# A change to a kernel

A Trainium2 kernel in raw Bass. Each change is traced through the code before it is run; then its result is given, and at the end why.

## The inputs

The reference program's inputs, by name, type and shape:

~~~text
L0_attn_x: float32 [16, 256, 128]
L0_attn_Wq: float32 [128, 128]
L0_attn_Wk: float32 [128, 128]
L0_attn_Wv: float32 [128, 128]
L0_attn_Wp: float32 [128, 128]
L0_attn_bp: float32 [128]
L0_attn_conv_w: float32 [128, 3]
L0_attn_conv_b: float32 [128]
L0_ffn_router_w: float32 [128, 8]
L0_ffn_router_b: float32 [8]
L0_ffn_gate_w: float32 [8, 128, 344]
L0_ffn_up_w: float32 [8, 128, 344]
L0_ffn_down_w: float32 [8, 344, 128]
L0_ffn_sh_gate_w: float32 [128, 344]
L0_ffn_sh_up_w: float32 [128, 344]
L0_ffn_sh_down_w: float32 [344, 128]
~~~

## The kernel

This version passes the check below. Parts that the changes do not touch are left out, as marked.

~~~python
from contextlib import ExitStack
import numpy as np
import concourse.bass as bass
from concourse import mybir
F32 = mybir.dt.float32
F32R = mybir.dt.float32r
I32 = mybir.dt.int32
ALU = mybir.AluOpType
ACT = mybir.ActivationFunctionType
AX = mybir.AxisListType
P = 128
BY_ACT = [0, 1, 4, 5]
NORM_VAR = [3, 11]
class Turn:
    def __init__(self, n, k, r, least):
        self.n, self.k, self.r, self.least = n, k, r, least
    def past(self, depth):
        if isinstance(self.n, int):
            return self.n >= depth
        assert self.least >= depth
        return True
def pipeline(eng, total, lag, ring, step, after={}, loop=True, peeled=1, first=0):
    def at(s, r, k, least):
        def turn(d):
            if isinstance(s, int):
                n = s - d
                return Turn(n, n % ring, n // ring, n) if 0 <= n < total else None
            return Turn(s - d, (k - d) % ring, r + (k - d) // ring, least - d)
        return turn
    def alone(steps):
        for s in steps:
            step(at(s, 0, s % ring, s))
            if s in after:
                after[s]()
    alone(range(first, peeled * ring if loop else total))
    if loop:
        with eng.Fori(peeled, total // ring) as r:
            for k in range(ring):
                step(at(r * ring + k, r, k, peeled * ring + k))
        if total - 1 in after:
            after[total - 1]()
    alone(range(total, total + lag))
def first_turn(d=0):
    return Turn(0, 0, 0, 0) if d == 0 else None
class Chain:
    def __init__(self, eng, sem, start=0, hold=None):
        self.eng, self.sem, self.n, self.hold = eng, sem, start, hold
    def link(self, ins):
        self.n = self.n + 1
        ins.then_inc(self.sem, 1)
        self.eng.wait_ge(self.sem, self.n)
        if self.hold is not None:
            self.eng.sem_inc(self.hold, 1)
def build(nc, x, wqT, wkvT, wpT, bp, conv_w, conv_b, router_w, router_b,
          gate_w, up_w, down_w, sh_gate_w, sh_up_w, sh_down_w, out, slots, pair_out):
    B, S, D = x.shape
    NT = B * S // P
    G = 4
    NG = NT // G
    GT = G * P
    BG = GT // S
    TB = S // P
    HEADS = 16
    HD = D // HEADS
    E, _, F = gate_w.shape
    FC = [P, P, F - 2 * P]
    NC = len(FC)
    TILES = NT * 2 + E
    REC = D + 4
    LOW, ROW, HIGH = slice(0, 2 + D), slice(2, 2 + D), slice(2, REC)
    GU = 2 * F
    WCOLS = 2 * GU + NC * 2 * P
    TOK = NT * P
    EPS = 1e-5
    assert D == P and len(FC) == 3 and 0 < FC[2] <= P and TILES % 8 == 0
    with ExitStack() as ctx:
        def sb(name, shape, dt=F32):
            return ctx.enter_context(nc.sbuf_tensor(name, shape, dt))
        def sem(name):
            return ctx.enter_context(nc.semaphore(name))
        acc = sb("acc", [P, NT, D])
        rec = sb("rec", [P, NT, REC])
        xT = sb("xT", [P, NT * P])
        W = sb("W", [P, E + 1, WCOLS], F32R)
# ... lines 85 to 91 left out
        before = sb("before", [P, P])
# ... lines 93 to 106 left out
        tile_ends = sb("tile_ends", [P, 2, TILES])
        tile_expert = sb("tile_expert", [P, TILES], I32)
        slot_lo = sb("slot_lo", [P, NT], I32)
        slot_hi = sb("slot_hi", [P, NT], I32)
        tile_no = sb("tile_no", [P, TILES])
        mv = sb("mv", [P, NT, 2])
        small = sb("small", [P, 14, NT])
        cols = sb("cols", [P, 6, E])
        counts_i = sb("counts_i", [P, 2, E], I32)
        dest = sb("dest", [P, 8], I32)
        wslot = sb("wslot", [P, 8])
        meta = sb("meta", [P, 4, 4])
        def area(base):
# ... lines 120 to 141 left out
        L = take(NT, E)
# ... lines 143 to 149 left out
        first = take(NT, E)
        pos = first
# ... lines 152 to 154 left out
        silu_s = take(NC, GT)
        h_s = take(NC, GT)
        y_s = take(G, D)
        FP = NC * P
# ... lines 159 to 164 left out
        xh_s = take(2, GT)
        xl_s = take(2, GT)
        hh_s = take(2 * NC, GT)
        hl_s = take(2 * NC, GT)
# ... lines 169 to 175 left out
        def w_down(e):
            return W[:, e, 2 * GU:WCOLS].rearrange("p (c w) -> p c w", c=NC)
        PS = ctx.enter_context(nc.psum_tensor("PS", [P, 8, 512], F32))
        y_psum = PS[:, 6:8, :].rearrange("p b (t w) -> p (b t) w", w=2 * P)
# ... lines 180 to 190 left out
        w_split = sem("w_split")
# ... lines 192 to 206 left out
        tiles_ready = sem("tiles_ready")
# ... lines 208 to 228 left out
        proj_added = sem("proj_added")
        sh_xh = sem("sh_xh")
        sh_xl = sem("sh_xl")
        sh_gu_mm = sem("sh_gu_mm")
        sh_silu = sem("sh_silu")
        sh_h = sem("sh_h")
        sh_hh = sem("sh_hh")
        sh_hl = sem("sh_hl")
        sh_y_mm = sem("sh_y_mm")
        sh_y_act = sem("sh_y_act")
        sh_step = sem("sh_step")
        sh_added = sem("sh_added")
        h_clear = sem("h_clear")
# ... lines 242 to 248 left out
        ex_hT_mm = sem("ex_hT_mm")
# ... lines 250 to 268 left out
        N_CONST = 8
        CLEARS = 9
        @block.sync
        def _(sp):
            for g in range(NG):
                sp.dma_start(acc[:, G * g:G * g + G, :], x_rows[:, G * g:G * g + G, :]).then_inc(x_in[g], 16)
            for dst, src in ((router_sb, router_w), (wq_sb, wqT), (wkv_sb, wkvT), (wp_sb, wpT), (cw, conv_w)):
                sp.dma_start(dst[:, :], src).then_inc(consts_in, 16)
            sp.dma_start(cb[:, :], conv_b.unsqueeze(1)).then_inc(consts_in, 16)
            sp.dma_start(rbias[:, :], router_b.partition_broadcast(P)).then_inc(consts_in, 16)
            sp.dma_start(bpb[:, :], bp.partition_broadcast(P)).then_inc(consts_in, 16)
            def load_weights(gate, up, down, k):
                sp.dma_start(stage[:, k, 0:F], gate).then_inc(stage_in[k], 16)
                sp.dma_start(stage[:, k, F:GU], up).then_inc(stage_in[k], 16)
                d = stage[:, k, GU:].rearrange("p (c w) -> p c w", c=NC)
                sp.dma_start(d[:, 0:2, :], down[0:2 * P, :].rearrange("(c p) w -> p c w", p=P)).then_inc(stage_in[k], 16)
                sp.dma_start(d[0:FC[2], 2, :], down[2 * P:F, :]).then_inc(stage_in[k], 16)
            sp.wait_ge(stage_clear, 1)
            load_weights(sh_gate_w, sh_up_w, sh_down_w, 0)
            load_weights(gate_w[0], up_w[0], down_w[0], 1)
            sp.wait_ge(pad_ready, 1)
            def clear_slots(i):
                n = TILES // CLEARS
                sp.dma_start(slot_rows[:, i * n:(i + 1) * n, :],
                             pad[:, :].unsqueeze(1).to_broadcast([P, n, REC])).then_inc(slots_cleared, 16)
            EARLY = CLEARS - (E - 2)
            for i in range(EARLY):
                clear_slots(i)
            for e in range(1, E):
                sp.wait_ge(w_split, e)
                load_weights(gate_w[e], up_w[e], down_w[e], (e + 1) % 2)
                if e >= 2:
                    clear_slots(EARLY + e - 2)
            sp.wait_ge(w_split, E + 1)
            sp.wait_ge(spread, 16 * 2 * NT)
            def xs_load(turn):
                t = turn(0)
                if t.past(2):
                    sp.wait_ge(ex_xT_mm, 4 * t.n - 4)
                    sp.sem_inc(sp_loads, 1)
                    sp.wait_ge(meta_ready, t.n - 1)
                    sp.sem_inc(sp_loads, 1)
                sp.dma_start(xs[:, 4 * t.k:4 * t.k + 4, :],
                             slot_rows[:, bass.ds(t.n * 4, 4), :]).then_inc(xs_in[t.k], 16)
            pipeline(sp, TILES // 4, 0, 2, xs_load)
            for j in range(4):
                sp.wait_ge(y_sent[j], 16 * TILES // 4)
            pair = pair_out.rearrange("(t p) d -> p t d", p=P)
            Q = NT // 4
            for j in range(4):
                sp.dma_start(xT[:, j * Q * P:(j + 1) * Q * P].rearrange("p (t d) -> p t d", d=D),
                             pair[:, j * Q:(j + 1) * Q, :]).then_inc(pair_in[j], 16)
                sp.dma_start(rec[:, j * Q:(j + 1) * Q, ROW],
                             pair[:, NT + j * Q:NT + (j + 1) * Q, :]).then_inc(pair_in[j], 16)
            for j in range(4):
                sp.wait_ge(fin_ready, j + 1)
                sp.dma_start(out_rows[:, j * Q:(j + 1) * Q, :], acc[:, j * Q:(j + 1) * Q, :]).then_inc(stored, 16)
            sp.wait_ge(stored, 64)
        @block.gpsimd
        def _(pool):
# ... lines 329 to 406 left out
            def send_step(turn):
# ... lines 408 to 411 left out
                for j in range(4):
                    if ahead and j == 2:
                        slot_data(ahead)
                    if t:
# ... lines 416 to 418 left out
                        pool.indirect_dma_start(out=pair_out,
                                                out_offset=bass.IndirectOffsetOnAxis(ap=dest[:, k:k + 1], axis=0),
                                                in_=y_buf[:, j, :], in_offset=None).then_inc(y_sent[j], 16)
            pipeline(pool, TILES // 4, 1, 2, send_step)
        @block.tensor
        def _(pe):
# ... lines 425 to 446 left out
            def products(out_ap, left, right):
# ... lines 448 to 450 left out
                return nc.tensor.matmul(out_ap, ll, rh, start=False, stop=True)
            def shared_gate_up(t, chunks):
                pe.wait_ge(sh_xl, t.n + 1)
                for c in chunks:
                    if t.past(1):
                        pe.wait_ge(sh_h, (t.n - 1) * NC + c + 1)
                    for which in range(2):
                        a = which * F + c * P
                        m = products(PS[0:FC[c], NC * which + c, :],
                                     (W[:, E, a:a + FC[c]], W[:, E, GU + a:GU + a + FC[c]]),
                                     (xh_s[:, t.k, :], xl_s[:, t.k, :]))
                    m.then_inc(sh_gu_mm, 1)
            def shared_begins():
                pe.wait_ge(w_split, 1)
                pe.wait_ge(kvm_ready, NG)
                shared_gate_up(first_turn(0), (0,))
            def attention_step(turn):
                if t := turn(0):
                    pe.wait_ge(xr_in[t.k], 16 * (t.r + 1))
                    if t.past(1):
                        pe.wait_ge(q_ready, t.n)
                    nc.tensor.matmul(PS[:, 0, :], wq_sb[:, :], xr[:, t.k, :], start=True, stop=True).then_inc(q_mm, 1)
                if t := turn(1):
                    pe.wait_ge(k_ready, t.n + 1)
                    pe.wait_ge(v_act, t.n + 1)
                    if t.past(1):
                        pe.wait_ge(kvm_ready, t.n)
                    for j in range(G):
                        b, i = j // TB, j % TB
                        m = nc.tensor.matmul(PS[:, 3, b * (D + 1):(b + 1) * (D + 1)], kb[:, t.k * G + j, :],
                                             vb[:, t.k * G + j, :], start=(i == 0), stop=(i == TB - 1))
                    m.then_inc(state_mm, 1)
                if t := turn(0):
                    for j in range(G):
                        m = nc.tensor.matmul(PS[:, 1 + j // 2, (j % 2) * 2 * D:(j % 2 + 1) * 2 * D],
                                             xr[:, t.k, j * P:(j + 1) * P], wkv_sb[:, :], start=True, stop=True)
                    m.then_inc(kv_mm, 1)
                if t := turn(2):
                    pe.wait_ge(attn_ready, t.n + 1)
                    if t.past(1):
                        pe.wait_ge(at_ready, t.n)
                    for j in range(G):
                        m = nc.tensor.transpose(PS[:, 6, j * P:(j + 1) * P], attn[:, j, :], ident[:, :])
                    m.then_inc(atT_mm, 1)
                    if isinstance(t.n, int) and t.n == NG - 1:
                        shared_gate_up(first_turn(0), range(1, NC))
                if t := turn(1):
                    pe.wait_ge(kvm_ready, t.n + 1)
                    pe.wait_ge(q_ready, t.n + 1)
                    if t.past(1):
                        pe.wait_ge(attn_ready, t.n)
                    for j in range(G):
                        w = D + HEADS
                        m = nc.tensor.matmul(PS[:, 4 + j // 2, (j % 2) * w:(j % 2 + 1) * w],
                                             qT[:, t.k, j * P:(j + 1) * P], kvm[:, t.k * BG + j // TB, :],
                                             start=True, stop=True)
                    m.then_inc(num_mm, 1)
                if t := turn(2):
                    pe.wait_ge(at_ready, t.n + 1)
                    if t.past(1):
                        pe.wait_ge(proj_added, t.n)
                    for j in range(G):
                        m = nc.tensor.matmul(PS[:, 7, j * D:(j + 1) * D], atT[:, t.k, j * P:(j + 1) * P], wp_sb[:, :],
                                             start=True, stop=True)
                    m.then_inc(proj_mm, 1)
            pipeline(pe, NG, 2, 2, attention_step, peeled=2,
                     after={0: count_tokens, 1: lambda: pe.wait_ge(counts_read, 1),
                            NG: shared_begins})
            def shared_step(turn):
                if t := turn(1):
                    shared_gate_up(t, range(NC))
                if y := turn(2):
                    pe.wait_ge(sh_hl, y.n * NC + NC)
                    if y.past(1):
                        pe.wait_ge(sh_added, y.n)
                    for j in range(G):
                        m = down(PS[:, 6 + j // 2, (j % 2) * 2 * P:(j % 2 + 1) * 2 * P], w_down(E),
                                 lambda c, h, j=j: (hh_s, hl_s)[h][0:FC[c], y.k * NC + c, j * P:(j + 1) * P])
                    m.then_inc(sh_y_mm, 1)
            def down(out_ap, wd, hidden):
                for c in range(NC):
                    nc.tensor.matmul(out_ap, hidden(c, 0), wd[0:FC[c], c, :], start=(c == 0), stop=False)
                    m = nc.tensor.matmul(out_ap[:, 0:D], hidden(c, 1), wd[0:FC[c], c, 0:P],
                                         start=False, stop=(c == NC - 1))
                return m
            def experts_of(first):
                return list(nc.values_load_multi_w_load_instructions(
                    tile_expert[0:1, bass.ds(first, 4)], engines=(mybir.EngineType.PE,), min_val=0, max_val=E - 1,
                    skip_runtime_bounds_check_because="a count of seven comparisons")[1])
            known = {}
            def expert_step(turn):
                if t := turn(1):
                    if t.k == 7:
                        known.update(enumerate(experts_of(t.n - 3), 4))
                    if t.k % 4 == 0:
                        known.update(enumerate(experts_of(t.n), t.k))
                if t := turn(0):
                    pe.wait_ge(xs_in[t.k // 4], 16 * (t.r + 1))
                    if t.past(1):
                        pe.wait_ge(ex_xl, t.n)
                    else:
                        pe.wait_ge(sh_h, NG * NC)
                    nc.tensor.transpose(PS[:, 4, 0:P], xs[:, t.k, ROW],
                                        ident[:, :]).then_inc(ex_xT_mm, 1)
                if t := turn(1):
                    w = W[:, bass.ds(known[t.k], 1), 0:2 * GU].rearrange("p e w -> p (e w)")
                    pe.wait_ge(ex_xl, t.n + 1)
                    if t.past(2):
                        pe.wait_ge(ex_h, t.n - 1)
                    p = t.k % 2
                    g, u = PS[:, p, 0:F], PS[:, 2 + p, 0:F]
                    nc.tensor.matmul(g, xh_e[:, p, :], w[:, 0:F], start=True, stop=False)
                    nc.tensor.matmul(g, xh_e[:, p, :], w[:, GU:GU + F], start=False, stop=False)
                    nc.tensor.matmul(u, xh_e[:, p, :], w[:, F:GU], start=True, stop=False)
                    nc.tensor.matmul(u, xh_e[:, p, :], w[:, GU + F:2 * GU], start=False, stop=False)
                    nc.tensor.matmul(g, xl_e[:, p, :], w[:, 0:F], start=False, stop=True)
                    nc.tensor.matmul(u, xl_e[:, p, :], w[:, F:GU], start=False, stop=True).then_inc(ex_gu_mm, 1)
                if t := turn(2):
                    pe.wait_ge(ex_h, t.n + 1)
                    if t.past(2):
                        pe.wait_ge(ex_hl, t.n - 1)
                    p = t.k % 2
                    for c in range(NC):
                        m = nc.tensor.transpose(PS[:, 6 + p, c * P:(c + 1) * P], h_e[:, p, c * P:(c + 1) * P], ident[:, :])
                    m.then_inc(ex_hT_mm, 1)
                if t := turn(3):
                    wd = W[:, bass.ds(known[t.k], 1), 2 * GU:WCOLS].rearrange("p e (c w) -> p (e c) w", c=NC)
                    pe.wait_ge(ex_hl, t.n + 1)
                    if t.past(1):
                        pe.wait_ge(ex_y, t.n)
                    p = t.k % 2
                    down(PS[:, 5, 0:2 * P], wd,
                         lambda c, h, p=p: (hh_e, hl_e)[h][0:FC[c], p, c * P:(c + 1) * P]).then_inc(ex_y_mm, 1)
            pipeline(pe, NG, 2, 2, shared_step, peeled=2, first=2,
                     after={NG: lambda: expert_step(first_turn)})
            pe.wait_ge(tiles_ready, 1)
            pe.wait_ge(w_split, E + 1)
            pe.wait_ge(h_clear, 1)
            pipeline(pe, TILES, 3, 8, expert_step, first=1)
        @block.scalar
        def _(act):
            def high_parts(turns):
                for n in turns:
                    act.wait_ge(stage_in[n % 2], 64 * (n // 2 + 1))
                    e = (n - 1) % (E + 1)
                    nc.scalar.copy(W[:, e, 0:GU], stage[:, n % 2, 0:GU])
                    nc.scalar.copy(w_down(e)[:, :, 0:P],
                                   stage[:, n % 2, GU:].rearrange("p (c w) -> p c w", c=NC)).then_inc(w_high_act, 1)
            def root(h):
                half = slice(h * NT // 2, (h + 1) * NT // 2)
                act.wait_ge(ln_step, NORM_VAR[h])
                nc.scalar.activation(small[:, 1, half], small[:, 0, half], ACT.Sqrt).then_inc(std_ready, 1)
            def norm_step(turn):
                t = turn(0)
                act.wait_ge(xT_mm, t.n + 1)
                nc.scalar.copy(xT[:, t.n * GT:(t.n + 1) * GT], PS[:, t.k, :]).then_inc(xT_out, 1)
            root(0)
            pipeline(act, NG, 0, 2, norm_step, loop=False,
# ... lines 609 to 613 left out
            def second_exponentials():
                act.wait_ge(shifted, 2)
                nc.scalar.activation(small[:, 5, :], small[:, 5, :], ACT.Exp).then_inc(exp_ready, 1)
                high_parts(BY_ACT[3:])
            def attention_step(turn):
                if t := turn(0):
                    act.dma_start(xr[:, t.k, :], xT[:, bass.ds(t.n * GT, GT)]).then_inc(xr_in[t.k], 16)
                if t := turn(1):
                    act.wait_ge(q_mm, t.n + 1)
                    if t.past(2):
                        act.wait_ge(num_mm, t.n - 1)
                    nc.scalar.activation(qT[:, t.k, :], PS[:, 0, :], ACT.Relu, scale=-1.0).then_inc(act_step, 1)
                    act.wait_ge(act_step, 2 * t.n + 1)
                    nc.scalar.activation(qT[:, t.k, :], qT[:, t.k, :], ACT.Exp, scale=-1.0).then_inc(q_act, 1)
                    act.wait_ge(kv_mm, t.n + 1)
                    if t.past(2):
                        act.wait_ge(state_mm, t.n - 1)
                    kk = kb[:, t.k * G:(t.k + 1) * G, :]
                    nc.scalar.activation(kk, kv_psum[:, :, 0:D], ACT.Relu, scale=-1.0).then_inc(act_step, 1)
                    nc.scalar.copy(vb[:, t.k * G:(t.k + 1) * G, 0:D], kv_psum[:, :, D:2 * D]).then_inc(v_act, 1)
                    act.wait_ge(act_step, 2 * t.n + 2)
                    nc.scalar.activation(kk, kk, ACT.Exp, scale=-1.0).then_inc(k_act, 1)
                if t := turn(1):
                    if t.past(2):
                        act.wait_ge(at_ready, t.n - 1)
                        act.sem_inc(act_holds, 1)
                    nc.scalar.activation(loc[:, t.k, :], xT[:, bass.ds(t.n * GT, GT)], ACT.Identity,
                                         bias=cb[:, 0:1], scale=cw[:, 1:2]).then_inc(loc_act, 1)
            act.wait_ge(xT_out, NG)
            pipeline(act, NG, 1, 2, attention_step, peeled=2,
                     after={0: first_exponentials, 1: second_exponentials})
            def shared_step(turn):
                if t := turn(3):
                    act.wait_ge(sh_y_mm, t.n + 1)
                    if t.past(1):
                        act.wait_ge(sh_added, t.n)
                    nc.scalar.copy(y_s, y_psum[:, :, P:2 * P]).then_inc(sh_y_act, 1)
                gu = turn(1)
                for c in range(NC + 1):
                    if gu and c < NC:
                        act.wait_ge(sh_gu_mm, gu.n * NC + c + 1)
                        if gu.past(1):
                            act.wait_ge(sh_h, (gu.n - 1) * NC + c + 1)
                        nc.scalar.activation(silu_s[0:FC[c], c, :], PS[0:FC[c], c, :], ACT.Silu).then_inc(sh_silu, 1)
                    if gu and c > 0:
                        act.wait_ge(sh_h, gu.n * NC + c)
                        if gu.past(2):
                            act.wait_ge(sh_y_mm, gu.n - 1)
                        f = FC[c - 1]
                        nc.scalar.copy(hh_s[0:f, gu.k * NC + c - 1, :], h_s[0:f, c - 1, :]).then_inc(sh_hh, 1)
                    if c == 0 and (t := turn(0)):
                        if t.past(2):
                            act.wait_ge(sh_gu_mm, NC * (t.n - 1))
                        nc.scalar.copy(xh_s[:, t.k, :], xT[:, bass.ds(t.n * GT, GT)]).then_inc(sh_xh, 1)
            def expert_step(turn):
                if t := turn(0):
                    act.wait_ge(ex_xT_mm, t.n + 1)
                    if t.past(2):
                        act.wait_ge(ex_gu_mm, t.n - 1)
                    p = t.k % 2
                    nc.scalar.copy(xh_e[:, p, :], PS[:, 4, 0:P]).then_inc(ex_xh, 1)
                if t := turn(1):
                    p = t.k % 2
                    act.wait_ge(ex_gu_mm, t.n + 1)
                    if t.past(2):
                        act.wait_ge(ex_h, t.n - 1)
                    nc.scalar.activation(silu_e[:, p, :], PS[:, p, 0:F], ACT.Silu).then_inc(ex_silu, 1)
                if t := turn(2):
                    p = t.k % 2
                    act.wait_ge(ex_hT_mm, t.n + 1)
                    if t.past(2):
                        act.wait_ge(ex_y_mm, t.n - 1)
                    nc.scalar.copy(hh_e[:, p, :], PS[:, 6 + p, 0:FP]).then_inc(ex_hh, 1)
                if t := turn(3):
                    p = t.k % 2
                    act.wait_ge(ex_y_mm, t.n + 1)
                    act.wait_ge(meta_ready, 2 * t.r + t.k // 4 + 1)
                    if t.past(2):
                        act.wait_ge(ex_y, t.n - 1)
                    nc.scalar.activation(y_half[:, p, :], PS[:, 5, P:2 * P], ACT.Copy,
                                         scale=wslot[:, t.k:t.k + 1]).then_inc(ex_y_act, 1)
            shared_step(first_turn)
            act.wait_ge(num_mm, NG)
            pipeline(act, NG, 3, 2, shared_step, peeled=2, first=1,
                     after={NG: lambda: expert_step(first_turn)})
            pipeline(act, TILES, 3, 8, expert_step, first=1)
        @block.vector
        def _(dve):
            V = nc.vector
            c = Chain(dve, ln_step)
            for h in range(2):
                half = slice(h * NT // 2, (h + 1) * NT // 2)
# ... lines 706 to 726 left out
                        m.then_inc(xn_ready, 1)
            c = Chain(dve, rt_step)
            def by_token(v):
                return v.unsqueeze(2).to_broadcast([P, NT, E])
            def by_expert(v):
                return v.unsqueeze(1).to_broadcast([P, NT, E])
            (m1, i1, m2, i2, ssum, e2, p1, p2, t1, t2, w1, w2, hi, lo) = (small[:, i, :] for i in range(14))
            dve.wait_ge(masks_ready, 1)
            dve.wait_ge(consts_in, 16 * N_CONST)
            dve.wait_ge(logits_mm, NG)
            c.link(V.tensor_tensor(L, PS[:, 4, 0:NT * E].rearrange("p (t e) -> p t e", e=E), by_expert(rbias[:, :]), ALU.add))
            c.link(V.tensor_reduce(m1, L, AX.X, ALU.max))
            V.tensor_tensor(ex, L, by_token(m1), ALU.subtract).then_inc(shifted, 1)
            def largest(values, m, i, mask):
                c.link(V.tensor_tensor(tmp, values, by_token(m), ALU.is_equal))
# ... lines 742 to 746 left out
            c.link(V.tensor_reduce(m2, L2, AX.X, ALU.max))
            V.tensor_tensor(e2, m2, m1, ALU.subtract).then_inc(shifted, 1)
            largest(L2, m2, i2, second)
            V.tensor_tensor(chosen, first, second, ALU.add).then_inc(chosen_ready, 1)
            n_tiles, ends, base = cols[:, 0, :], cols[:, 1, :], cols[:, 2, :]
            def experts_tiles():
                dve.wait_ge(exp_ready, 1)
                V.tensor_reduce(ssum, ex, AX.X, ALU.add)
                dve.wait_ge(counts_mm, 1)
                V.tensor_copy(totals, PS[:, 6, NT * E:2 * NT * E].rearrange("p (t e) -> p e t", e=E))
                V.tensor_copy(pos, PS[:, 6, 0:NT * E].rearrange("p (t e) -> p t e", e=E)).then_inc(counts_read, 1)
                dve.wait_ge(counts_read, 1)
                flat = "p e t -> p (e t)"
# ... lines 760 to 765 left out
                c.link(V.tensor_tensor_scan(ends, ones[:, 0:E], n_tiles, 0.0, ALU.mult, ALU.add))
            def pairs_slots():
                c.link(V.tensor_tensor(base, ends, n_tiles, ALU.subtract))
                c.link(V.tensor_scalar(base, base, float(P), None, ALU.mult))
                c.link(V.tensor_tensor(upto, upto, totals, ALU.subtract))
                c.link(V.tensor_tensor(upto, upto, base.unsqueeze(2).to_broadcast([P, E, NT]), ALU.add))
                c.link(V.tensor_tensor(pos, pos, upto.rearrange("p e t -> p t e"), ALU.add))
                c.link(V.tensor_tensor(pos, pos, chosen, ALU.mult))
                dve.wait_ge(bias_added, 1)
            def lower_and_higher():
                c.link(V.tensor_reduce(hi, pos, AX.X, ALU.max))
                c.link(V.tensor_reduce(lo, pos, AX.X, ALU.add))
                c.link(V.tensor_tensor(lo, lo, hi, ALU.subtract))
                V.tensor_scalar(slot_hi[:, :], hi, float(REC // 2), 1.0, ALU.mult, ALU.add)
                V.tensor_scalar(slot_lo[:, :], lo, float(REC // 2), None, ALU.mult)
                dve.wait_ge(exp_ready, 2)
                c.link(V.reciprocal(p1, ssum))
                c.link(V.tensor_tensor(p2, e2, p1, ALU.mult))
            def weights():
                c.link(V.scalar_tensor_tensor(t1, p1, 1e-20, p2, ALU.add, ALU.add))
                c.link(V.reciprocal(t2, t1))
                c.link(V.tensor_tensor(w1, p1, t2, ALU.mult))
                c.link(V.tensor_tensor(w2, p2, t2, ALU.mult))
                c.link(V.tensor_tensor(t1, i1, i2, ALU.is_lt))
                c.link(V.tensor_tensor(t2, i1, i2, ALU.is_gt))
                c.link(V.tensor_tensor(p1, w1, t1, ALU.mult))
                c.link(V.tensor_tensor(p2, w2, t2, ALU.mult))
                c.link(V.tensor_tensor(rec[:, :, 1], p1, p2, ALU.add))
                c.link(V.tensor_tensor(p1, w1, t2, ALU.mult))
                c.link(V.tensor_tensor(p2, w2, t1, ALU.mult))
                V.tensor_tensor(rec[:, :, REC - 1], p1, p2, ALU.add).then_inc(routed, 1)
            num_psum = [PS[:, 4 + b, 0:2 * (D + HEADS)].rearrange("p (t w) -> p t w", t=2) for b in range(2)]
            seq = "p (b s) -> p b s"
            def attention_step(turn):
                if t := turn(1):
                    dve.wait_ge(state_mm, t.n + 1)
                    if t.past(2):
                        dve.wait_ge(num_mm, t.n - 1)
                    st = PS[:, 3, 0:BG * (D + 1)].rearrange("p (b w) -> p b w", b=BG)
                    km = kvm[:, t.k * BG:(t.k + 1) * BG, :]
                    V.tensor_tensor(km[:, :, 0:D], st[:, :, 0:D], head_block[:, :, :].rearrange("p h d -> p (h d)")
                                    .unsqueeze(1).to_broadcast([P, BG, D]), ALU.mult)
                    V.tensor_tensor(km[:, :, D:D + HEADS], st[:, :, D:D + 1].to_broadcast([P, BG, HEADS]),
                                    head_rows[:, :].unsqueeze(1).to_broadcast([P, BG, HEADS]), ALU.mult).then_inc(kvm_ready, 1)
                if t := turn(0):
                    dve.wait_ge(q_act, t.n + 1)
                    V.scalar_tensor_tensor(qT[:, t.k, :], PS[:, 0, :], 0.0, qT[:, t.k, :],
                                           ALU.max, ALU.add).then_inc(q_ready, 1)
                if t := turn(2):
                    dve.wait_ge(atT_mm, t.n + 1)
                    dve.wait_ge(loc_ready, t.n + 1)
                    if t.past(2):
                        dve.wait_ge(proj_mm, t.n - 1)
                    V.tensor_tensor(atT[:, t.k, :], PS[:, 6, :], loc[:, t.k, :], ALU.add).then_inc(at_ready, 1)
                if t := turn(0):
                    dve.wait_ge(k_act, t.n + 1)
                    kk = kb[:, t.k * G:(t.k + 1) * G, :]
                    V.scalar_tensor_tensor(kk, kv_psum[:, :, 0:D], 0.0, kk, ALU.max, ALU.add).then_inc(k_ready, 1)
                if t := turn(1):
                    dve.wait_ge(num_mm, t.n + 1)
                    for b in range(2):
                        m = V.tensor_scalar(den[:, 2 * b:2 * b + 2, :], num_psum[b][:, :, D:D + HEADS], 1e-6, None, ALU.max)
                    m.then_inc(num_step, 1)
                    l3 = loc[:, t.k, :].rearrange(seq, s=S)
                    x3 = xT[:, bass.ds(t.n * GT, GT)].rearrange(seq, s=S)
                    dve.wait_ge(loc_act, t.n + 1)
                    V.scalar_tensor_tensor(l3[:, :, 1:S], x3[:, :, 0:S - 1], cw[:, 0:1], l3[:, :, 1:S],
                                           ALU.mult, ALU.add).then_inc(conv_step, 1)
                    dve.wait_ge(num_step, 2 * t.n + 1)
                    V.reciprocal(rden, den).then_inc(num_step, 1)
                    dve.wait_ge(conv_step, t.n + 1)
                    V.scalar_tensor_tensor(l3[:, :, 0:S - 1], x3[:, :, 1:S], cw[:, 2:3], l3[:, :, 0:S - 1],
                                           ALU.mult, ALU.add).then_inc(loc_ready, 1)
                    dve.wait_ge(num_step, 2 * t.n + 2)
                    if t.past(1):
                        dve.wait_ge(atT_mm, t.n)
                    for b in range(2):
                        m = V.tensor_tensor(attn[:, 2 * b:2 * b + 2, :].rearrange("p t (h d) -> p t h d", d=HD),
                                            num_psum[b][:, :, 0:D].rearrange("p t (h d) -> p t h d", d=HD),
                                            rden[:, 2 * b:2 * b + 2, :].unsqueeze(3).to_broadcast([P, 2, HEADS, HD]),
                                            ALU.mult)
                    m.then_inc(attn_ready, 1)
                if t := turn(2):
                    dve.wait_ge(proj_mm, t.n + 1)
                    a = acc[:, bass.ds(t.n * G, G), :].rearrange("p t d -> p (t d)")
                    V.tensor_tensor(a, PS[:, 7, :], a, ALU.add).then_inc(proj_added, 1)
            def shared_step(turn):
                if t := turn(3):
                    dve.wait_ge(sh_y_act, t.n + 1)
                    a = acc[:, bass.ds(t.n * G, G), :]
                    V.tensor_tensor(a, y_psum[:, :, 0:P], a, ALU.add).then_inc(sh_step, 1)
                    dve.wait_ge(sh_step, t.n + 1)
                    V.tensor_tensor(a, a, y_s, ALU.add).then_inc(sh_added, 1)
                gu = turn(1)
                for c in range(NC + 1):
                    if gu and c < NC:
                        f, m = FC[c], gu.n * NC + c
                        dve.wait_ge(sh_silu, m + 1)
                        if gu.past(1):
                            dve.wait_ge(sh_hl, m - NC + 1)
                        V.tensor_tensor(h_s[0:f, c, :], PS[0:f, NC + c, :], silu_s[0:f, c, :], ALU.mult).then_inc(sh_h, 1)
                    if gu and c > 0:
                        f, c1 = FC[c - 1], c - 1
                        dve.wait_ge(sh_hh, gu.n * NC + c)
                        V.tensor_tensor(hl_s[0:f, gu.k * NC + c1, :], h_s[0:f, c1, :],
                                        hh_s[0:f, gu.k * NC + c1, :].bitcast(F32), ALU.subtract).then_inc(sh_hl, 1)
                    if c == 0 and (t := turn(0)):
                        dve.wait_ge(sh_xh, t.n + 1)
                        V.tensor_tensor(xl_s[:, t.k, :], xT[:, bass.ds(t.n * GT, GT)], xh_s[:, t.k, :].bitcast(F32),
                                        ALU.subtract).then_inc(sh_xl, 1)
            pipeline(dve, NG, 2, 2, attention_step, peeled=2,
                     after={0: experts_tiles, 1: pairs_slots, 2: lower_and_higher, 3: weights,
                            NG - 1: lambda: shared_step(first_turn)})
            V.memset(h_e[:, :, F:FP], 0.0).then_inc(h_clear, 1)
            def expert_step(turn):
                if t := turn(0):
                    dve.wait_ge(ex_xh, t.n + 1)
                    p = t.k % 2
                    V.tensor_tensor(xl_e[:, p, :], PS[:, 4, 0:P], xh_e[:, p, :].bitcast(F32),
                                    ALU.subtract).then_inc(ex_xl, 1)
                if t := turn(1):
                    p = t.k % 2
                    dve.wait_ge(ex_silu, t.n + 1)
                    if t.past(2):
                        dve.wait_ge(ex_hT_mm, t.n - 1)
                    V.tensor_tensor(h_e[:, p, 0:F], PS[:, 2 + p, 0:F], silu_e[:, p, :], ALU.mult).then_inc(ex_h, 1)
                if t := turn(2):
                    p = t.k % 2
                    dve.wait_ge(ex_hh, t.n + 1)
                    V.tensor_tensor(hl_e[:, p, :], PS[:, 6 + p, 0:FP], hh_e[:, p, :].bitcast(F32),
                                    ALU.subtract).then_inc(ex_hl, 1)
                if t := turn(3):
                    p = t.k % 2
                    dve.wait_ge(ex_y_act, t.n + 1)
                    if t.past(4):
                        dve.wait_ge(y_sent[t.k % 4], 16 * (2 * t.r + t.k // 4))
                    V.scalar_tensor_tensor(y_buf[:, t.k % 4, :], PS[:, 5, 0:P],
                                           wslot[:, t.k:t.k + 1], y_half[:, p, :], ALU.mult, ALU.add).then_inc(ex_y, 1)
            pipeline(dve, NG, 3, 2, shared_step, peeled=2, first=1,
                     after={NG: lambda: expert_step(first_turn)})
            pipeline(dve, TILES, 3, 8, expert_step, first=1)
            Q = NT // 4
            for j in range(4):
                dve.wait_ge(pair_in[j], 32)
                a = acc[:, j * Q:(j + 1) * Q, :]
                V.tensor_tensor(a, a, xT[:, j * Q * P:(j + 1) * Q * P].rearrange("p (t d) -> p t d", d=D),
                                ALU.add).then_inc(fin_step, 1)
                dve.wait_ge(fin_step, j + 1)
                V.tensor_tensor(a, a, rec[:, j * Q:(j + 1) * Q, ROW], ALU.add).then_inc(fin_ready, 1)
_SHAPES = [("L0_attn_bp", None), ("L0_attn_conv_w", None), ("L0_attn_conv_b", None), ("L0_ffn_router_w", None),
           ("L0_ffn_router_b", None), ("L0_ffn_gate_w", None), ("L0_ffn_up_w", None), ("L0_ffn_down_w", None),
           ("L0_ffn_sh_gate_w", None), ("L0_ffn_sh_up_w", None), ("L0_ffn_sh_down_w", None)]
def kernel(**inputs):
# ... lines 919 to 922 left out
    def dram(name, a):
        a = np.ascontiguousarray(a)
        arrays[name] = a
        return nc.dram_tensor(name, a.shape, mybir.dt.from_np(a.dtype), kind="ExternalInput").ap()
# ... lines 927 to 931 left out
    out = nc.dram_tensor("out", x.shape, F32, kind="ExternalOutput").ap()
    tokens, d = x.shape[0] * x.shape[1], x.shape[2]
    n_slots = (2 * tokens // P + inputs["L0_ffn_gate_w"].shape[0]) * P
    slots = nc.dram_tensor("slots", (n_slots, d + 4), F32, kind="Internal").ap()
    pair_out = nc.dram_tensor("pair_out", (2 * tokens + n_slots, d), F32, kind="Internal").ap()
# ... lines 937 to 940 left out
~~~

## The check

Each version is built for the chip and then run in the instruction-level simulator with its race detector on. The run must end, and the outputs must be finite and agree with the reference within bounds. A version can fail by a data race, a semaphore race, a deadlock, NaN or inf, wrong values, a read of memory that it has not written, or a refusal by the build. The simulator fills memory that was never written with NaN and refuses most reads of bytes that still belong to an earlier tile.

## Change 1, to the kernel above

~~~diff
--- before.py
+++ after.py
@@ -40,8 +40,12 @@
         if total - 1 in after:
             after[total - 1]()
     alone(range(total, total + lag))
-def first_turn(d=0):
-    return Turn(0, 0, 0, 0) if d == 0 else None
+def item(n, ring):
+    return Turn(n, n % ring, n // ring, n)
+def single(n, d, ring):
+    return lambda at: item(n, ring) if at == d else None
+def known(t, n):
+    return isinstance(t.n, int) and t.n == n
 class Chain:
     def __init__(self, eng, sem, start=0, hold=None):
         self.eng, self.sem, self.n, self.hold = eng, sem, start, hold
@@ -110,7 +114,7 @@
         slot_hi = sb("slot_hi", [P, NT], I32)
         tile_no = sb("tile_no", [P, TILES])
         mv = sb("mv", [P, NT, 2])
-        small = sb("small", [P, 14, NT])
+        small = sb("small", [P, 16, NT])
         cols = sb("cols", [P, 6, E])
         counts_i = sb("counts_i", [P, 2, E], I32)
         dest = sb("dest", [P, 8], I32)
@@ -463,7 +467,7 @@
             def shared_begins():
                 pe.wait_ge(w_split, 1)
                 pe.wait_ge(kvm_ready, NG)
-                shared_gate_up(first_turn(0), (0,))
+                shared_gate_up(item(0, 2), (0,))
             def attention_step(turn):
                 if t := turn(0):
                     pe.wait_ge(xr_in[t.k], 16 * (t.r + 1))
@@ -492,8 +496,8 @@
                     for j in range(G):
                         m = nc.tensor.transpose(PS[:, 6, j * P:(j + 1) * P], attn[:, j, :], ident[:, :])
                     m.then_inc(atT_mm, 1)
-                    if isinstance(t.n, int) and t.n == NG - 1:
-                        shared_gate_up(first_turn(0), range(1, NC))
+                    if known(t, NG - 1):
+                        shared_gate_up(item(0, 2), range(1, NC))
                 if t := turn(1):
                     pe.wait_ge(kvm_ready, t.n + 1)
                     pe.wait_ge(q_ready, t.n + 1)
@@ -523,6 +527,8 @@
                     pe.wait_ge(sh_hl, y.n * NC + NC)
                     if y.past(1):
                         pe.wait_ge(sh_added, y.n)
+                    else:
+                        pe.wait_ge(proj_added, NG)
                     for j in range(G):
                         m = down(PS[:, 6 + j // 2, (j % 2) * 2 * P:(j % 2 + 1) * 2 * P], w_down(E),
                                  lambda c, h, j=j: (hh_s, hl_s)[h][0:FC[c], y.k * NC + c, j * P:(j + 1) * P])
@@ -537,23 +543,21 @@
                 return list(nc.values_load_multi_w_load_instructions(
                     tile_expert[0:1, bass.ds(first, 4)], engines=(mybir.EngineType.PE,), min_val=0, max_val=E - 1,
                     skip_runtime_bounds_check_because="a count of seven comparisons")[1])
-            known = {}
+            experts = {}
             def expert_step(turn):
                 if t := turn(1):
                     if t.k == 7:
-                        known.update(enumerate(experts_of(t.n - 3), 4))
+                        experts.update(enumerate(experts_of(t.n - 3), 4))
                     if t.k % 4 == 0:
-                        known.update(enumerate(experts_of(t.n), t.k))
+                        experts.update(enumerate(experts_of(t.n), t.k))
                 if t := turn(0):
                     pe.wait_ge(xs_in[t.k // 4], 16 * (t.r + 1))
                     if t.past(1):
                         pe.wait_ge(ex_xl, t.n)
-                    else:
-                        pe.wait_ge(sh_h, NG * NC)
                     nc.tensor.transpose(PS[:, 4, 0:P], xs[:, t.k, ROW],
                                         ident[:, :]).then_inc(ex_xT_mm, 1)
                 if t := turn(1):
-                    w = W[:, bass.ds(known[t.k], 1), 0:2 * GU].rearrange("p e w -> p (e w)")
+                    w = W[:, bass.ds(experts[t.k], 1), 0:2 * GU].rearrange("p e w -> p (e w)")
                     pe.wait_ge(ex_xl, t.n + 1)
                     if t.past(2):
                         pe.wait_ge(ex_h, t.n - 1)
@@ -569,24 +573,29 @@
                     pe.wait_ge(ex_h, t.n + 1)
                     if t.past(2):
                         pe.wait_ge(ex_hl, t.n - 1)
+                    else:
+                        pe.wait_ge(sh_added, NG)
                     p = t.k % 2
                     for c in range(NC):
                         m = nc.tensor.transpose(PS[:, 6 + p, c * P:(c + 1) * P], h_e[:, p, c * P:(c + 1) * P], ident[:, :])
                     m.then_inc(ex_hT_mm, 1)
                 if t := turn(3):
-                    wd = W[:, bass.ds(known[t.k], 1), 2 * GU:WCOLS].rearrange("p e (c w) -> p (e c) w", c=NC)
+                    wd = W[:, bass.ds(experts[t.k], 1), 2 * GU:WCOLS].rearrange("p e (c w) -> p (e c) w", c=NC)
                     pe.wait_ge(ex_hl, t.n + 1)
                     if t.past(1):
                         pe.wait_ge(ex_y, t.n)
                     p = t.k % 2
                     down(PS[:, 5, 0:2 * P], wd,
                          lambda c, h, p=p: (hh_e, hl_e)[h][0:FC[c], p, c * P:(c + 1) * P]).then_inc(ex_y_mm, 1)
-            pipeline(pe, NG, 2, 2, shared_step, peeled=2, first=2,
-                     after={NG: lambda: expert_step(first_turn)})
-            pe.wait_ge(tiles_ready, 1)
-            pe.wait_ge(w_split, E + 1)
-            pe.wait_ge(h_clear, 1)
-            pipeline(pe, TILES, 3, 8, expert_step, first=1)
+            def experts_begin():
+                pe.wait_ge(sh_h, NG * NC)
+                pe.wait_ge(tiles_ready, 1)
+                pe.wait_ge(w_split, E + 1)
+                pe.wait_ge(h_clear, 1)
+                expert_step(single(0, 0, 8))
+                expert_step(lambda d: item(1 - d, 8) if d < 2 else None)
+            pipeline(pe, NG, 2, 2, shared_step, peeled=2, first=2, after={NG: experts_begin})
+            pipeline(pe, TILES, 3, 8, expert_step, first=2)
         @block.scalar
         def _(act):
             def high_parts(turns):
@@ -642,6 +651,10 @@
             act.wait_ge(xT_out, NG)
             pipeline(act, NG, 1, 2, attention_step, peeled=2,
                      after={0: first_exponentials, 1: second_exponentials})
+            def shared_high(t):
+                if t.past(2):
+                    act.wait_ge(sh_gu_mm, NC * (t.n - 1))
+                nc.scalar.copy(xh_s[:, t.k, :], xT[:, bass.ds(t.n * GT, GT)]).then_inc(sh_xh, 1)
             def shared_step(turn):
                 if t := turn(3):
                     act.wait_ge(sh_y_mm, t.n + 1)
@@ -661,10 +674,8 @@
                             act.wait_ge(sh_y_mm, gu.n - 1)
                         f = FC[c - 1]
                         nc.scalar.copy(hh_s[0:f, gu.k * NC + c - 1, :], h_s[0:f, c - 1, :]).then_inc(sh_hh, 1)
-                    if c == 0 and (t := turn(0)):
-                        if t.past(2):
-                            act.wait_ge(sh_gu_mm, NC * (t.n - 1))
-                        nc.scalar.copy(xh_s[:, t.k, :], xT[:, bass.ds(t.n * GT, GT)]).then_inc(sh_xh, 1)
+                    if c == 0 and (t := turn(0)) and t.past(2):
+                        shared_high(t)
             def expert_step(turn):
                 if t := turn(0):
                     act.wait_ge(ex_xT_mm, t.n + 1)
@@ -692,11 +703,13 @@
                         act.wait_ge(ex_y, t.n - 1)
                     nc.scalar.activation(y_half[:, p, :], PS[:, 5, P:2 * P], ACT.Copy,
                                          scale=wslot[:, t.k:t.k + 1]).then_inc(ex_y_act, 1)
-            shared_step(first_turn)
+            for n in range(2):
+                shared_high(item(n, 2))
             act.wait_ge(num_mm, NG)
             pipeline(act, NG, 3, 2, shared_step, peeled=2, first=1,
-                     after={NG: lambda: expert_step(first_turn)})
-            pipeline(act, TILES, 3, 8, expert_step, first=1)
+                     after={NG: lambda: expert_step(single(0, 0, 8)),
+                            NG + 1: lambda: expert_step(lambda d: item(1 - d, 8) if d < 2 else None)})
+            pipeline(act, TILES, 3, 8, expert_step, first=2)
         @block.vector
         def _(dve):
             V = nc.vector
@@ -730,7 +743,8 @@
                 return v.unsqueeze(2).to_broadcast([P, NT, E])
             def by_expert(v):
                 return v.unsqueeze(1).to_broadcast([P, NT, E])
-            (m1, i1, m2, i2, ssum, e2, p1, p2, t1, t2, w1, w2, hi, lo) = (small[:, i, :] for i in range(14))
+            (m1, i1, m2, i2, ssum, e2, p1, p2, t1, t2, w1, w2, hi, lo, first_low, second_low) = (
+                small[:, i, :] for i in range(16))
             dve.wait_ge(masks_ready, 1)
             dve.wait_ge(consts_in, 16 * N_CONST)
             dve.wait_ge(logits_mm, NG)
@@ -773,7 +787,7 @@
                 c.link(V.tensor_tensor(pos, pos, chosen, ALU.mult))
                 dve.wait_ge(bias_added, 1)
             def lower_and_higher():
-                c.link(V.tensor_reduce(hi, pos, AX.X, ALU.max))
+                V.tensor_reduce(hi, pos, AX.X, ALU.max)
                 c.link(V.tensor_reduce(lo, pos, AX.X, ALU.add))
                 c.link(V.tensor_tensor(lo, lo, hi, ALU.subtract))
                 V.tensor_scalar(slot_hi[:, :], hi, float(REC // 2), 1.0, ALU.mult, ALU.add)
@@ -784,18 +798,44 @@
             def weights():
                 c.link(V.scalar_tensor_tensor(t1, p1, 1e-20, p2, ALU.add, ALU.add))
                 c.link(V.reciprocal(t2, t1))
-                c.link(V.tensor_tensor(w1, p1, t2, ALU.mult))
-                c.link(V.tensor_tensor(w2, p2, t2, ALU.mult))
-                c.link(V.tensor_tensor(t1, i1, i2, ALU.is_lt))
-                c.link(V.tensor_tensor(t2, i1, i2, ALU.is_gt))
-                c.link(V.tensor_tensor(p1, w1, t1, ALU.mult))
-                c.link(V.tensor_tensor(p2, w2, t2, ALU.mult))
-                c.link(V.tensor_tensor(rec[:, :, 1], p1, p2, ALU.add))
-                c.link(V.tensor_tensor(p1, w1, t2, ALU.mult))
-                c.link(V.tensor_tensor(p2, w2, t1, ALU.mult))
+                V.tensor_tensor(w1, p1, t2, ALU.mult)
+                V.tensor_tensor(w2, p2, t2, ALU.mult)
+                V.tensor_tensor(first_low, i1, i2, ALU.is_lt)
+                c.link(V.tensor_tensor(second_low, i1, i2, ALU.is_gt))
+                V.tensor_tensor(m1, w1, first_low, ALU.mult)
+                V.tensor_tensor(m2, w2, second_low, ALU.mult)
+                V.tensor_tensor(p1, w1, second_low, ALU.mult)
+                c.link(V.tensor_tensor(p2, w2, first_low, ALU.mult))
+                V.tensor_tensor(rec[:, :, 1], m1, m2, ALU.add)
                 V.tensor_tensor(rec[:, :, REC - 1], p1, p2, ALU.add).then_inc(routed, 1)
             num_psum = [PS[:, 4 + b, 0:2 * (D + HEADS)].rearrange("p (t w) -> p t w", t=2) for b in range(2)]
             seq = "p (b s) -> p b s"
+            def shared_low(t):
+                dve.wait_ge(sh_xh, t.n + 1)
+                V.tensor_tensor(xl_s[:, t.k, :], xT[:, bass.ds(t.n * GT, GT)], xh_s[:, t.k, :].bitcast(F32),
+                                ALU.subtract).then_inc(sh_xl, 1)
+            def shared_step(turn):
+                if t := turn(3):
+                    dve.wait_ge(sh_y_act, t.n + 1)
+                    a = acc[:, bass.ds(t.n * G, G), :]
+                    V.tensor_tensor(a, y_psum[:, :, 0:P], a, ALU.add).then_inc(sh_step, 1)
+                    dve.wait_ge(sh_step, t.n + 1)
+                    V.tensor_tensor(a, a, y_s, ALU.add).then_inc(sh_added, 1)
+                gu = turn(1)
+                for c in range(NC + 1):
+                    if gu and c < NC:
+                        f, m = FC[c], gu.n * NC + c
+                        dve.wait_ge(sh_silu, m + 1)
+                        if gu.past(1):
+                            dve.wait_ge(sh_hl, m - NC + 1)
+                        V.tensor_tensor(h_s[0:f, c, :], PS[0:f, NC + c, :], silu_s[0:f, c, :], ALU.mult).then_inc(sh_h, 1)
+                    if gu and c > 0:
+                        f, c1 = FC[c - 1], c - 1
+                        dve.wait_ge(sh_hh, gu.n * NC + c)
+                        V.tensor_tensor(hl_s[0:f, gu.k * NC + c1, :], h_s[0:f, c1, :],
+                                        hh_s[0:f, gu.k * NC + c1, :].bitcast(F32), ALU.subtract).then_inc(sh_hl, 1)
+                    if c == 0 and (t := turn(0)) and t.past(2):
+                        shared_low(t)
             def attention_step(turn):
                 if t := turn(1):
                     dve.wait_ge(state_mm, t.n + 1)
@@ -817,6 +857,9 @@
                     if t.past(2):
                         dve.wait_ge(proj_mm, t.n - 1)
                     V.tensor_tensor(atT[:, t.k, :], PS[:, 6, :], loc[:, t.k, :], ALU.add).then_inc(at_ready, 1)
+                    for n in range(2):
+                        if known(t, NG - 2 + n):
+                            shared_low(item(n, 2))
                 if t := turn(0):
                     dve.wait_ge(k_act, t.n + 1)
                     kk = kb[:, t.k * G:(t.k + 1) * G, :]
@@ -846,36 +889,13 @@
                                             ALU.mult)
                     m.then_inc(attn_ready, 1)
                 if t := turn(2):
+                    if known(t, NG - 1):
+                        shared_step(single(0, 1, 2))
                     dve.wait_ge(proj_mm, t.n + 1)
                     a = acc[:, bass.ds(t.n * G, G), :].rearrange("p t d -> p (t d)")
                     V.tensor_tensor(a, PS[:, 7, :], a, ALU.add).then_inc(proj_added, 1)
-            def shared_step(turn):
-                if t := turn(3):
-                    dve.wait_ge(sh_y_act, t.n + 1)
-                    a = acc[:, bass.ds(t.n * G, G), :]
-                    V.tensor_tensor(a, y_psum[:, :, 0:P], a, ALU.add).then_inc(sh_step, 1)
-                    dve.wait_ge(sh_step, t.n + 1)
-                    V.tensor_tensor(a, a, y_s, ALU.add).then_inc(sh_added, 1)
-                gu = turn(1)
-                for c in range(NC + 1):
-                    if gu and c < NC:
-                        f, m = FC[c], gu.n * NC + c
-                        dve.wait_ge(sh_silu, m + 1)
-                        if gu.past(1):
-                            dve.wait_ge(sh_hl, m - NC + 1)
-                        V.tensor_tensor(h_s[0:f, c, :], PS[0:f, NC + c, :], silu_s[0:f, c, :], ALU.mult).then_inc(sh_h, 1)
-                    if gu and c > 0:
-                        f, c1 = FC[c - 1], c - 1
-                        dve.wait_ge(sh_hh, gu.n * NC + c)
-                        V.tensor_tensor(hl_s[0:f, gu.k * NC + c1, :], h_s[0:f, c1, :],
-                                        hh_s[0:f, gu.k * NC + c1, :].bitcast(F32), ALU.subtract).then_inc(sh_hl, 1)
-                    if c == 0 and (t := turn(0)):
-                        dve.wait_ge(sh_xh, t.n + 1)
-                        V.tensor_tensor(xl_s[:, t.k, :], xT[:, bass.ds(t.n * GT, GT)], xh_s[:, t.k, :].bitcast(F32),
-                                        ALU.subtract).then_inc(sh_xl, 1)
             pipeline(dve, NG, 2, 2, attention_step, peeled=2,
-                     after={0: experts_tiles, 1: pairs_slots, 2: lower_and_higher, 3: weights,
-                            NG - 1: lambda: shared_step(first_turn)})
+                     after={0: experts_tiles, 1: pairs_slots, 2: lower_and_higher, 3: weights})
             V.memset(h_e[:, :, F:FP], 0.0).then_inc(h_clear, 1)
             def expert_step(turn):
                 if t := turn(0):
@@ -901,9 +921,10 @@
                         dve.wait_ge(y_sent[t.k % 4], 16 * (2 * t.r + t.k // 4))
                     V.scalar_tensor_tensor(y_buf[:, t.k % 4, :], PS[:, 5, 0:P],
                                            wslot[:, t.k:t.k + 1], y_half[:, p, :], ALU.mult, ALU.add).then_inc(ex_y, 1)
-            pipeline(dve, NG, 3, 2, shared_step, peeled=2, first=1,
-                     after={NG: lambda: expert_step(first_turn)})
-            pipeline(dve, TILES, 3, 8, expert_step, first=1)
+            pipeline(dve, NG, 3, 2, shared_step, peeled=2, first=2,
+                     after={NG: lambda: expert_step(single(0, 0, 8)),
+                            NG + 1: lambda: expert_step(lambda d: item(1 - d, 8) if d < 2 else None)})
+            pipeline(dve, TILES, 3, 8, expert_step, first=2)
             Q = NT // 4
             for j in range(4):
                 dve.wait_ge(pair_in[j], 32)
~~~

### Trace

1. Hunks in order.
 - Helpers: `first_turn` goes; `item`, `single` and a module-level `known` arrive.
 - `small`: 14 to 16 rows.
 - PE attention: `shared_gate_up(item(0, 2), ...)`.
 - PE `shared_step`: for y 0, `proj_added >= NG`.
 - PE experts: dict renamed `experts`; the `sh_h` wait moves to `experts_begin`; new `sh_added >= NG` before banks 6 and 7; tiles 0 and 1 are started after shared step NG.
 - ACT: `shared_high` for groups 0 and 1 up front; expert tiles 0 and 1 after steps NG and NG+1.
 - DVE routing: fewer links, scratch moved to `first_low`, `second_low`, `m1`, `m2`.
 - DVE: `shared_low` 0 and 1 and shared group 0 move inside `attention_step`; the shared pipeline starts at 2; expert hooks as on ACT.

2. Names. Every printed `first_turn` use is replaced. PE's dict was a local `known`; with it gone, `known(t, NG - 1)` finds the module function. Both indexed uses read `experts[t.k]`. `shared_low` and DVE's `shared_step` are defined before the attention pipeline runs. `known` is false for a loop turn's symbolic n; turn(2) is NG-2 and NG-1 in the Python steps NG and NG+1, so each hook fires once. Names resolve.

3. Does thinning the chain lose an order? The `hi` reduce has no increment, but the `lo` reduce after it has, and its wait precedes the read of both. The Trainium skill (PSUM page) calls the VectorE queue strict FIFO; its VectorE page warns that a same-engine read after write needs a semaphore. Here each dependent read follows a wait on a later instruction: `w1, w2, first_low` precede the linked `second_low`; `m1, m2, p1` precede the linked `p2`; the two `rec` writes follow. Overwriting `p1` and `p2` follows their reads by the wait on `second_low`. `m1` and `m2` were last read in `ex`, `e2` and `largest`, before earlier links. `rec` column 1 is w1·[i1<i2] + w2·[i1>i2], as before; column REC-1 is the opposite choice. The last instruction's `routed` increment follows both writes. `rt_step` now ends lower (11 links in `weights` become 4); no printed line waits on it from another engine, and left-out lines are not guessed at.

4. Start of the shared part. ACT finishes attention step NG, then copies `xh_s` 0 and 1, `sh_xh` = 2, then waits `num_mm >= NG`. Its last attention waits reach only `at_ready >= NG-2`, `num_mm >= NG-2` style values, none from DVE step NG's new `shared_low`. DVE step NG: `at_ready` becomes NG-1, then `sh_xh >= 1`, `sh_xl` = 1. PE step NG needs that `at_ready`, does proj NG-2, and `shared_begins` waits `sh_xl >= 1`: met. Banks 0 and 3 are free by `q_ready >= NG` and `kvm_ready >= NG`.

5. Does DVE group 0 before `proj_mm >= NG` make a cycle? DVE step NG+1: `atT_mm >= NG`, `at_ready` = NG, `sh_xh >= 2`, `sh_xl` = 2, then `shared_step(single(0, 1, 2))`, which waits `sh_silu` 1, 2, 3 and `sh_hh` 1, 2, 3. PE step NG+1 waits `attn_ready >= NG` (from DVE step NG), transposes, and runs chunks 1 and 2 before proj; group 0 has no `sh_h` wait. So `sh_gu_mm` reaches 3 without DVE's group 0. ACT step 1 does silu 0, silu 1, high 0, silu 2, high 1, high 2, each met by DVE's matching order. Then proj needs `at_ready >= NG` and `proj_added >= NG-1`, both earlier on DVE. No cycle.

6. Banks there: chunks 1 and 2 write 1, 4, 2, 5. Banks 1 and 2 were released by `k_ready` and `v_act >= NG` at step NG, 4 and 5 by `attn_ready >= NG`. Proj writes 7 while DVE reads 3 to 5 and ACT 0 to 2: different banks. PE shared step 2: group 1 waits `sh_h` 1, 2, 3 per chunk; y 0 waits `sh_hl >= 3` and the new `proj_added >= NG`, so DVE has left bank 7 and, by `at_ready`, bank 6. That wait is met because DVE adds proj after group 0, independently of y.

7. Low/high parts from group 2: ACT step 1 skips turn(0) (1 is not past 2), step 2 copies group 2 after `sh_gu_mm >= 3`, so PE has read `xh_s` 0. `sh_gu_mm` also implies `sh_xl >= 1`, so DVE has read it. DVE step 2 waits `sh_xh >= 3`. With NG=8 as example, loop and last groups follow the same two-slot rule: group 7 after `sh_gu_mm >= 18`. Count totals are NG for both semaphores: 2 + (NG-2).

8. Does h_s, hl_s or the earlier `xh_s` slot 1 share bytes with attention data, such as `atT` read by the last proj? `area` and `take` are partly left out, with no printed overlap; this stays open and is not counted as a fault. `small` grows by 2·NT·4 bytes; the total cannot be formed.

9. Expert start on PE after step NG: `sh_h >= NG*NC` needs DVE step NG, whose inputs come from ACT step NG and PE step NG. `h_clear` precedes DVE's shared pipeline. `w_split >= E+1` was already implied at this place, since SP waits for it before loading `xs`. The `tiles_ready` increment is left out. Tile 0 goes to bank 4, `ex_xT_mm` = 1. Tile 1 waits `ex_xl >= 1`: ACT after NG copies, DVE after NG subtracts. Then `ex_xT_mm` = 2, and tile 0's gate/up waits `ex_xl >= 1` and writes banks 0 and 2, already read by `sh_h`. `experts_of(0)` loads after `tiles_ready` and gives keys 0 to 3.

10. PE step NG+1 next: y NG-1 waits `sh_hl >= NG*NC` and `sh_added >= NG-1`. DVE step NG+1 gives the latter before its expert hook, using ACT step NG+1, which needs only `sh_y_mm >= NG-1` from PE step NG. ACT after NG+1 waits `ex_xT_mm >= 2` and `ex_gu_mm >= 1`: already issued. DVE after NG+1 gives `ex_xl` = 2 and `ex_h` = 1. The final `sh_y_mm` = NG, `sh_y_act` = NG, `sh_added` = NG follow in order.

11. PE pipeline from step 2: tile 2 turn(0) waits `ex_xl >= 2`; tile 1 uses banks 1 and 3, free by `sh_h`; tile 0's hidden transpose into bank 6 waits `ex_h >= 1` and `sh_added >= NG`. Could y still be read there? Both ACT's `y_s` copy and DVE's add precede `sh_added`, so no. Tile 1 repeats the wait for bank 7; tile 2 uses `ex_hl >= 1`. A loop step with k=0 has turn(1).k=7 and reloads keys 4 to 7 with n-3, unchanged. The epilogue still drains tile TILES-1 = turn(3). All three engines skip exactly steps 0 and 1 with `first=2`.

12. Remaining risk is hidden storage sharing and a hidden numeric wait on `rt_step`. The riskiest printed access is the early expert transpose into banks 6 and 7, closed by `pe.wait_ge(sh_added, NG)`; next is y 0 over proj, closed by `pe.wait_ge(proj_added, NG)`. No printed line yields a race or cycle; the forecast is a pass.

Verdict before the run: it passes the check (chance of passing: 82 in 100).

### Result

The version passed the check.

## Why change 1 passed

A near version failed with a data race:

~~~text
PsumBankConflict: PSUM bank conflict (core 0): Activation READ(PS) and the earlier PE WRITE(PS) both use PSUM bank 6, partitions 0-31, and nothing orders them: the earlier instruction is PE instruction #588 and engine Activation is only synchronized with PE instructions through #578.
Prior Instruction I-1436 :  PE Matmult out=[dt.float32@PS_set+3328:[[4096, 128], [1, 128]]] in=[dt.float32@ident_set:[[128, 128], [1, 128]], dt.float32@work_set+4528:[[7368, 128], [1, 128]]] start_tensor_calc=True stop_tensor_calc=True is_transpose=True tile_size=(128, 128) tile_position=(0, 0)  update:S[ex_hT_mm]++1
[cut]
~~~

From that version to this one:

~~~diff
--- before.py
+++ after.py
@@ -574,4 +574,6 @@
                     if t.past(2):
                         pe.wait_ge(ex_hl, t.n - 1)
+                    else:
+                        pe.wait_ge(sh_added, NG)
                     p = t.k % 2
                     for c in range(NC):
~~~

The tightest place is banks 6 and 7, where the last shared output meets the first expert transposes. Tiles 0 and 1 now start inside the shared pipeline: DVE raises `ex_h` to 1 in its hook after step NG+1, while ACT's `y_s` copy and DVE's add of group NG-1 come in step NG+2. For tile 1, `ex_h >= 2`, raised after step NG+2, still shows that bank 7 was read; for tile 0, `pe.wait_ge(ex_h, t.n + 1)` alone no longer shows that bank 6 was read. `pe.wait_ge(sh_added, NG)`, for tiles 0 and 1, does: the last add follows `sh_y_act`, hence the copy.

The near version lacks exactly that wait. Its message names a PE transpose that updates `ex_hT_mm`, at PS+3328: bank 6 (3072) plus 256, chunk 2 of an even tile. The Activation reader is not named; likely it is `nc.scalar.copy(y_s, ...)`, since the `hh_e` copy waits on `ex_hT_mm`.

In the kernel before the change, tile 0's `ex_silu` and `ex_h` came after the whole shared pipeline on ACT and DVE, so `ex_h` gave the order.

The rule is in the message and in the Trainium skill's PSUM page: two engines may not touch one bank and quadrant unordered. Earlier, `pe.wait_ge(proj_added, NG)` likewise frees bank 7 for y 0; no run of the new order is shown without it. The kernel before the change passed without it, since there group 0's `sh_hl` came after the last `proj_added` on DVE.

On a chip. No chip run of this version is shown, and a pass in the simulator leaves that open.

The trace in hindsight. The forecast was right. Step 11 decided it: `sh_added` = NG follows both reads of banks 6 and 7, and step 12 ranks that access first.

Step 4, "reach only `at_ready >= NG-2`, `num_mm >= NG-2` style values", is false: ACT's last attention step also waits `q_mm >= NG` and `kv_mm >= NG`. PE step NG-1 gives both, so no cycle arises.

Step 10, "needs only `sh_y_mm >= NG-1`", is false: the copy also waits `sh_added >= NG-2`, given by DVE step NG.

Step 3 (`rt_step`), step 8 (`area`, `take`) and step 9 (`tiles_ready`) rested on left-out lines. The pass settles them for the check.

To carry over. When the next phase's first items are started inside the previous phase's pipeline, recheck each PSUM bank they reuse: a semaphore that implied the old reads only by program order may now rise before them.
